# A change to a kernel

A Trainium2 kernel in raw Bass. Each change is traced through the code before it is run; then its result is given, and at the end why.

## The inputs

From the reference program:

~~~python
kernel_name = 'mk_seq_postln_d2_jaxref_r8_3cc907'
~~~

The reference program's inputs, by name, type and shape:

~~~text
L0_attn_x: float32 [4, 512, 128]
L0_attn_w_qkv: float32 [128, 384]
L0_attn_wo: float32 [128, 128]
L0_attn_lambda_q1: float32 [8]
L0_attn_lambda_q2: float32 [8]
L0_attn_lambda_k1: float32 [8]
L0_attn_lambda_k2: float32 [8]
L0_attn_norm_w: float32 [16, 8]
L0_ffn_w_gate: float32 [352, 128]
L0_ffn_w_up: float32 [352, 128]
L0_ffn_w_down: float32 [128, 352]
L1_attn_Wq: float32 [128, 1024]
L1_attn_bq: float32 [1024]
L1_attn_Wk: float32 [128, 256]
L1_attn_bk: float32 [256]
L1_attn_Wv: float32 [128, 256]
L1_attn_bv: float32 [256]
L1_attn_Wo: float32 [1024, 128]
L1_attn_bo: float32 [128]
L1_ffn_Wr: float32 [128, 8]
L1_ffn_br: float32 [8]
L1_ffn_ln_g: float32 [128]
L1_ffn_ln_b: float32 [128]
L1_ffn_W1: float32 [8, 128, 512]
L1_ffn_b1: float32 [8, 512]
L1_ffn_W2: float32 [8, 512, 128]
L1_ffn_b2: float32 [8, 128]
~~~

## The kernel

This version passes the check below. Parts that the changes do not touch are left out, as marked.

~~~python
from contextlib import ExitStack
import concourse.bass as bass
from concourse import mybir
ALU = mybir.AluOpType
ACT = mybir.ActivationFunctionType
AX = mybir.AxisListType.X
F32 = mybir.dt.float32
BF16 = mybir.dt.bfloat16
U32 = mybir.dt.uint32
P = 128
BATCH, T, E = 4, 512, 128
NT = T // P
A_LEAD = 13
H0, HD0 = 16, 8
NG = 8
HF = 4
# ... lines 17 to 21 left out
RMS_EPS = 1e-6
# ... lines 23 to 31 left out
LN_EPS = 1e-5
# ... lines 33 to 37 left out
NORMS = ("norm1", "experts", "att0", "ffn0", "moe")
TURNS = ("router", "experts", "ffn0", "att1")
EXPERTS = ((0, 1, 2), (3, 4), (5, 6), (7, 8))
def counts(names, first):
    return {name: i + 1 for i, name in enumerate(n for n in names if not (first and n in ("norm1", "router", "experts", "moe")))}
def build(nc, x, w_qkv, wo, lq1, lq2, lk1, lk2, norm_w, w_gate, w_up, w_down,
# ... lines 44 to 46 left out
    parts_dram = nc.dram_tensor("qk_parts", (2, 3, P, T), BF16, kind="Internal").ap()
    with ExitStack() as ctx:
        def sb(name, shape, dt=F32):
            return ctx.enter_context(nc.sbuf_tensor(name, shape, dt))
        row_signals = []
        def sem(name):
            return ctx.enter_context(nc.semaphore(name))
        def sig(name):
            row_signals.append(sem(name))
            return row_signals[-1]
        cst = sb("cst", [P, P + HF + 1 + NE])
        ident, jmask = cst[:, 0:P], cst[:, P:P + HF]
        rot_sign, rank = cst[:, P + HF:P + HF + 1], cst[:, P + HF + 1:]
        bmask = sb("bmask", [P, 3, P], BF16)
# ... lines 61 to 67 stand in the diff
        lam_s = sb("lam_s", [P, 4])
        lam = sb("lam", [P, 1])
        nw_sb = sb("nw_sb", [P, P])
        wgT = sb("wgT", [P, 2, FF0])
        wdT = sb("wdT", [P, 3, E])
        wq_sb = sb("wq_sb", [P, 2, NQ * D1])
        wk_sb = sb("wk_sb", [P, 2, NKV, 2, D1])
        wv_sb = sb("wv_sb", [P, NKV * D1])
        wo1_sb = sb("wo1_sb", [P, 8, E])
        bqk = sb("bqk", [P, 2, 12])
        bv_sb = sb("bv_sb", [P, NKV * D1])
        bo_sb = sb("bo_sb", [P, E])
# ... lines 80 to 83 left out
        w2_sb = sb("w2_sb", [P, NE, FF1 // P, E])
        b1_sb = sb("b1_sb", [P, NE, FF1 // P])
        b2_sb = sb("b2_sb", [NE, E])
        XN = sb("XN", [P, NT, E])
        XP = sb("XP", [P, NT, E])
        xnT = sb("xnT", [P, T])
        X = sb("X", [P, NT, E])
        Z = sb("Z", [P, NT, E])
# ... lines 92 to 98 stand in the diff
        kpad = KPAD[:, :].rearrange("p (g j n) -> p g j n", g=NG, j=HF)
        prob0 = PROB[:, 0:2 * HF * 2 * T].rearrange("p (s j k n) -> p s j k n", s=2, j=HF, k=2)
        prob1 = PROB[:, :].rearrange("p (s h n) -> p s h n", s=2, h=4)
        qst = SH[:, 0:2048].bitcast(BF16).rearrange("p (g n) -> p g n", g=NG)
        kst = SH[:, 2048:4096].bitcast(BF16).rearrange("p (g n) -> p g n", g=NG)
        split = SH[:, 0:1536].bitcast(BF16).rearrange("p (c s n) -> p c s n", c=2, s=3)
        osb = SH[:, 5632:6144]
        rem = SH[:, 1536:2560].rearrange("p (c n) -> p c n", c=2)
# ... lines 107 to 112 left out
        oall = SH2[:, 0:1152].rearrange("p (g j d) -> p g j d", j=HF, d=HD0 + 1)
        rs = SH2[:, 1152:1280].rearrange("p (g j) -> p g j", j=HF)
        od = SH2[:, 1280:2304].rearrange("p (u g h d) -> p u g h d", u=2, h=2, d=HD0)
        rms = SH2[:, 2304:2432].rearrange("p (u g) -> p u g", u=2)
        on = SH2[:, 2432:2944].rearrange("p (d h q) -> p d h q", h=H0, q=NT)
# ... lines 118 to 147 left out
        setup_pool = sem("setup_pool")
# ... lines 149 to 170 left out
        mparts_ready = sig("mparts_ready")
        mtp_ready = sig("mtp_ready")
        mrow_ready = sig("mrow_ready")
        av0_done = sig("av0_done")
        o0_out = sig("o0_out")
        o0_tp = sig("o0_tp")
        o0_kept = sig("o0_kept")
        ms_ready = sig("ms_ready")
        rms_ready = sig("rms_ready")
# ... lines 180 to 186 stand in the diff
        silu_done = sig("silu_done")
        hid_done = sig("hid_done")
        hq_ready = sig("hq_ready")
        htp_ready = sig("htp_ready")
        hT_ready = sig("hT_ready")
        proj1 = sig("proj1")
        rope_ready = sig("rope_ready")
        qk_ready = sig("qk_ready")
# ... lines 195 to 211 left out
        att1_sum = sig("att1_sum")
# ... lines 213 to 226 left out
        def _(sp):
# ... lines 228 to 232 left out
            for i, v in enumerate((lq1, lk1, lq2, lk2)):
                ffn_loads.append((lam_in[:, i], bcast(v, HD0)))
            ffn_loads.append((nw_sb[:, :], bcast(norm_w, P)))
            qk_loads = [(wq_sb[:, 0], Wq), (wk_in[:, :], Wk)]
            loads = [
                (wo0_sb[:, :], wo), (rope_sb[:, :, :], rope),
                (wv_sb[:, :], Wv), (wo1_sb[:, :, :], Wo.rearrange("(c p) n -> p c n", p=P)),
                (bv_sb[:, :], bcast(bv, NKV * D1)), (bo_sb[:, :], bcast(bo, E)),
# ... lines 241 to 264 left out
            def load_terms():
                for c, (dst, part) in enumerate(((kst, K_PART), (qst, Q_PART))):
                    for t in range(NTERM):
                        src = parts_dram[1 - c, part[t]].rearrange("(g r) n -> r g n", g=NG)
                        sp.dma_start(dst[16 * t:16 * t + 16], src).then_inc(terms_in, 16)
            def give_out(row, n):
                sp.wait_ge(ln_done, n)
                sp.dma_start(out_rows[bass.ds(row, 1)].rearrange("a p t e -> (a p) t e"), XP[:, :, :]).then_inc(row_out, 16)
            late = [terms_in, kst_edge, keys_ready, mparts_ready, mrow_ready, max1_in, s1_ready, exp1_done, av1_done,
                    oT_ready, y_ready, ln_done, row_out, dve_order, pool_order]
# ... lines 275 to 284 left out
            def body(row, first, last):
                norm = counts(NORMS, first)
                for g in range(NG):
# ... lines 288 to 290 left out
                if not last:
                    sp.wait_ge(ln_done, norm["att0"])
# ... lines 293 to 295 left out
                for g in range(NKV):
                    sp.wait_ge(mrow_ready, NG + g + 1)
# ... lines 298 to 300 left out
                if not first:
                    give_out(row - 1, norm["moe"])
# ... lines 303 to 306 left out
            for dst, src in ((cst[:, 0:P], const[:, 0:P]), (cst[:, P:], const[:, 3 * P:]), (wqkv_sb[:, :], w_qkv)):
                sp.dma_start(dst, src).then_inc(first_in, 16)
            fetch(0)
            sp.wait_ge(setup_pool, 2)
            for dst, src in ffn_loads:
                sp.dma_start(dst, src, allow_slow_non_contiguous=True).then_inc(ffn_in, 16)
            for dst, src in qk_loads:
                sp.dma_start(dst, src, allow_slow_non_contiguous=True).then_inc(qk_in, 16)
# ... lines 315 to 317 left out
            for dst, src in loads:
                sp.dma_start(dst, src, allow_slow_non_contiguous=True).then_inc(weights_in, 16)
# ... lines 320 to 325 left out
                body(row, False, False)
            body(BATCH - 1, False, True)
            give_out(BATCH - 1, 3)
            sp.wait_ge(row_out, 16)
        @block.gpsimd
        def _(pool):
            for i in range(2):
                pool.memset(w_in[96:128, 384 * i + 256:384 * i + 384], 0.0).then_inc(setup_pool, 1)
# ... lines 334 to 345 stand in the diff
                pool.wait_ge(row_opened[0], 1)
                pool.sem_clear(row_opened[0])
                own[0] = 0
            own = [0]
            def step(ins):
                ins.then_inc(pool_order, 1)
# ... lines 352 to 357 stand in the diff
                    step(pool.tensor_copy(split[:, c, 1], rem[:, c]))
                    settle()
                    pool.tensor_tensor(split[:, c, 2], rem[:, c], split[:, c, 1], ALU.subtract).then_inc(parts_ready, 1)
            def clear_terms():
                pool.wait_ge(parts_ready, 2)
                pool.wait_ge(parts_out, 32)
                step(pool.memset(kst[96:128], 0.0))
                settle()
# ... lines 366 to 369 left out
            def body(first, last):
                def max_parts(i, mdone, upto):
                    pool.wait_ge(mdone, upto)
                    if i:
                        pool.wait_ge(mparts_ready, i)
# ... lines 375 to 377 left out
                    if i >= NG:
                        pool.wait_ge(lse_ready, i - NG + 1)
                        step(pool.tensor_tensor(lsum[:, i % 2, 0], m, lsum[:, i % 2, 1], ALU.subtract))
                        settle()
                        m = lsum[:, i % 2, 0]
                    part = [mparts[:, i % 2, 16 * s:16 * s + 16] for s in range(3)]
                    step(pool.tensor_copy(part[0], m))
                    settle()
                    step(pool.tensor_tensor(mrem[:, :], m, part[0], ALU.subtract))
                    settle()
# ... lines 388 to 399 stand in the diff
                pool.memset(k1[64:128, :, 0], 0.0).then_inc(k1_zero, 1)
                pool.wait_ge(k1_zero, 1)
                if not last:
                    split_next()
                for g in range(NKV):
                    max_parts(NG + g, max1_done, 16 * (g + 1))
                    if not last and g == 0:
                        pool.wait_ge(mparts_ready, NG + 1)
                        clear_terms()
                next_row(mparts_ready, NG + NKV)
            split_next()
            clear_terms()
            next_row(kst_edge, 1)
            body(True, False)
# ... lines 414 to 419 stand in the diff
                dve.wait_ge(done, n)
                dve.sem_inc(row_ended, 1)
                dve.wait_ge(row_opened[1], 1)
                dve.sem_clear(row_opened[1])
                own[0] = 0
            own = [0]
            def step(ins):
                ins.then_inc(dve_order, 1)
                own[0] += 1
            def settle():
                dve.wait_ge(dve_order, own[0])
            def rest_of_next():
                for c in range(2):
                    dve.wait_ge(hi_ready, c + 1)
                    dve.tensor_tensor(rem[:, c], ps[:, 6 + c, :], split[:, c, 0], ALU.subtract).then_inc(rem_ready, 1)
            def values_of_next():
                dve.wait_ge(proj0, 3)
                dve.tensor_copy(v0[:, :, :, 0:HD0], ps[:, 6, :].rearrange("p (t h d) -> p t h d", t=NT, h=H0)).then_inc(v0_ready, 1)
            def keys_of_next(groups):
                dve.wait_ge(terms_in, 16 * 2 * NTERM)
                dve.wait_ge(kst_edge, 1)
                for g in groups:
                    for j in range(HF):
                        dve.tensor_scalar(kpad[:, g, j, :], kst[:, g], jmask[:, j:j + 1], None, ALU.mult).then_inc(keys_ready, 1)
# ... lines 444 to 449 left out
            def quantise(src, n, step, settle):
# ... lines 451 to 453 left out
                wide = lambda t: t.rearrange("p (b a) -> p b a", a=1).broadcast_to([P, nb, QB])
                a, c = qa[:, 0:n], qn[:, 0:n]
                step(dve.tensor_reduce(s, blk(src), AX, ALU.max, apply_absolute_value=True)); settle()
                step(dve.tensor_scalar(s, s, 1.0 / 6.0, 1e-12, ALU.mult, ALU.max)); settle()
                step(dve.reciprocal(r, s)); settle()
                step(dve.tensor_scalar(r, r, 1.0 - 2.0 ** -24, None, ALU.mult)); settle()
                step(dve.tensor_tensor(blk(a), blk(src), wide(r), ALU.mult)); settle()
                step(dve.tensor_scalar(c.bitcast(U32), a.bitcast(U32), EXPONENT, None, ALU.bitwise_and)); settle()
                step(dve.tensor_scalar(c, c, 1.0, 1.5 * 2.0 ** 22, ALU.max, ALU.mult)); settle()
# ... lines 463 to 469 stand in the diff
            dve.wait_ge(ffn_in, 16 * n_loads[0])
            setup(dve.tensor_copy(bmask[:, 0], ident))
            setup(dve.tensor_copy(bmask[:, 1:3], masks_in.rearrange("p (a n) -> p a n", a=2)))
            for i in range(2):
                setup(dve.tensor_tensor(lam_w[:, i], lam_in[:, 2 * i], lam_in[:, 2 * i + 1], ALU.mult))
            settle_setup()
            setup(dve.tensor_reduce(lam_s[:, 0:2], lam_w[:, :, :], AX, ALU.add))
# ... lines 477 to 479 left out
            setup(dve.scalar_tensor_tensor(lam[:, :], lam_s[:, 2:3], LAMBDA_INIT, lam_s[:, 3:4], ALU.add, ALU.subtract))
            setup(dve.tensor_scalar(nw_sb[:, :], nw_sb[:, :], 1.0 - LAMBDA_INIT, None, ALU.mult))
# ... lines 482 to 486 left out
            setup(dve.tensor_scalar(wq_sb[:, 0], wq_sb[:, 0], D1 ** -0.5, None, ALU.mult))
            setup(dve.tensor_scalar(bqk[:, :, 0:8], bqk[:, :, 0:8], D1 ** -0.5, None, ALU.mult))
            settle_setup()
            setup(dve.tensor_scalar(wq_h[:, 1, :, 0], wq_h[:, 0, :, 1], -1.0, None, ALU.mult))
            setup(dve.tensor_copy(wq_h[:, 1, :, 1], wq_h[:, 0, :, 0]))
            wk_h = wk_in[:, :].rearrange("p (g a d) -> p g a d", a=2, d=D1 // 2)
            for i in range(2):
                to = wk_sb[:, :, :, i, :].rearrange("p u g (a d) -> p u g a d", a=2)
                setup(dve.tensor_copy(to[:, 0], wk_h))
                setup(dve.tensor_scalar(to[:, 1, :, 0], wk_h[:, :, 1], -1.0, None, ALU.mult))
                setup(dve.tensor_copy(to[:, 1, :, 1], wk_h[:, :, 0]))
            setup(dve.tensor_scalar(bqk[:, 1], bqk[:, 1], rot_sign, None, ALU.mult))
            keys_of_next(range(NG))
            settle_setup()
            lam_ready[0] = lam_at
            wide = lambda t: t.rearrange("p (t a) -> p t a", a=1).broadcast_to([P, NT, E])
            each = lambda t: t.rearrange("p (t a) -> p t a", a=1).broadcast_to([P, NT, NE])
            every = lambda t: t.rearrange("p (a n) -> p a n", a=1).broadcast_to([P, NT, NE])
            tiles = lambda bank: ps[:, bank, :].rearrange("p (t n) -> p t n", t=NT)
            def centre(src):
                for t in range(NT):
                    step(dve.bn_stats(bn[:, t], src[:, t]))
                settle()
                for t in range(NT):
                    ins = dve.bn_aggr(mv[:, t], bn[:, t])
                    if t < NT - 1:
# ... lines 513 to 522 stand in the diff
            def layer_norm(n, x_, base, dst, extra=()):
                step(dve.tensor_tensor(Z[:, :, :], x_[:, :, :], base, ALU.add)); settle()
                for e in extra:
                    step(dve.tensor_tensor(Z[:, :, :], Z[:, :, :], e, ALU.add)); settle()
                centre(Z)
                scale(n, Z, dst)
            L, EX, IS, OH, OG = (rt[:, i] for i in range(5))
            top, se, gate, mw = (rs1[:, i] for i in range(4))
# ... lines 531 to 537 stand in the diff
                step(dve.tensor_reduce(top, L, AX, ALU.max)); settle()
                step(dve.tensor_tensor(IS, L, each(top), ALU.is_equal))
                dve.tensor_tensor(OG, L, each(top), ALU.subtract).then_inc(lc_ready, 1); settle()
                step(dve.tensor_tensor(IS, IS, every(rank), ALU.mult)); settle()
                step(dve.tensor_reduce(mw, IS, AX, ALU.max)); settle()
                step(dve.tensor_tensor(OH, IS, each(mw), ALU.is_equal)); settle()
            def router_gate():
                dve.wait_ge(le_ready, 1)
# ... lines 546 to 554 stand in the diff
                for e in steps:
                    if e == 0:
                        continue
                    d = e - 1
                    dve.wait_ge(oh_ready, 1)
                    dve.wait_ge(down_ready, d + 1)
                    for t in range(NT):
                        src, g = ps[:, 2 + d % 2, t * P:(t + 1) * P], OG[:, t, d:d + 1]
                        if d == 0:
                            ins = dve.tensor_scalar(acc[:, t], src, g, None, ALU.mult)
                        else:
                            ins = dve.scalar_tensor_tensor(acc[:, t], src, g, acc[:, t], ALU.mult, ALU.add)
                        ins.then_inc(comb_done, 1)
                    dve.wait_ge(comb_done, NT * (d + 1))
            def sum_experts():
                dve.wait_ge(bias2_ready, 1)
                step(dve.tensor_tensor(Z[:, :, :], XP[:, :, :], tiles(2), ALU.add)); settle()
# ... lines 572 to 580 stand in the diff
                if not first:
                    sum_att1()
                for s in range(-4, 18):
                    for c in range(4):
                        a = HF * s + c + A_LEAD
                        if 0 <= a < HF * 2 * NG:
                            ga = a // 8
                            for u in range(2):
                                r = 2 * a + u
                                dve.wait_ge(a0_ready, r + 1)
                                if r % 16 == 0 and ga >= 2:
                                    dve.wait_ge(mparts_ready, ga - 1)
# ... lines 593 to 599 left out
                        if c == 3 and s % 2 == 1 and s >= 3:
                            g = (s - 3) // 2
                            dve.wait_ge(o0_tp, g + 1)
                            src = ps[:, 7, :].rearrange("p (q j r) -> p q j r", q=NT, j=HF)[:, :, :, 0:HD0 + 1]
                            dve.tensor_copy(oall[:, NT * g:NT * g + NT], src).then_inc(o0_kept, 1)
                    if not first:
                        if s == -4:
# ... lines 607 to 614 stand in the diff
                            router_gate()
# ... lines 616 to 626 stand in the diff
                    step(dve.tensor_tensor(od[:, u], oall[:, :, u::2, 0:HD0], w, ALU.mult))
                settle()
                step(dve.tensor_tensor(od[:, 0], od[:, 0], od[:, 1], ALU.subtract)); settle()
# ... lines 630 to 637 stand in the diff
                for q in range(NT):
                    dst = on[:, :, :, q].rearrange("p d (g h) -> p g h d", h=2)
                    dve.tensor_tensor(dst, o4[:, q], nw_sb[:, :].rearrange("p (g h d) -> p g h d", h=2, d=HD0), ALU.mult).then_inc(on_ready, 1)
                if not first:
                    combine(EXPERTS[0])
                dve.wait_ge(y_ready, 1)
                layer_norm(norm["att0"], XN, tiles(4), X[:, :, :])
                dve.wait_ge(ln_done, norm["att0"])
                quantise(X[:, :, :].rearrange("p t n -> p (t n)"), T, step, settle)
                settle()
                dve.tensor_copy(xq.rearrange("p t n -> p (t n)"), qa[:, 0:T]).then_inc(xq_ready, 1)
                if not first:
                    combine(EXPERTS[1])
                for t in range(NT):
                    dve.wait_ge(silu_done, t + 1)
                    dve.tensor_tensor(hid[:, t], hact[:, t], ps[:, 4 + 2 * (t % 2) + 1, 0:FF0], ALU.mult).then_inc(hid_done, 1)
# ... lines 654 to 657 left out
                if not first:
                    combine(EXPERTS[2])
                dve.wait_ge(y_ready, 2)
                layer_norm(norm["ffn0"], X, tiles(6), X[:, :, :])
                if not first:
                    dve.wait_ge(ln_done, norm["ffn0"])
                    combine(EXPERTS[3])
                    sum_experts()
                bvw = bv_sb[:, :].rearrange("p (a n) -> p a n", a=1).broadcast_to([P, 2, NKV * D1])
                for i in range(2):
                    dve.wait_ge(proj1, 1 + i)
                    dve.tensor_tensor(v1[:, 2 * i:2 * i + 2], ps[:, 4 + i, :].rearrange("p (t n) -> p t n", t=2),
                                           bvw, ALU.add).then_inc(v1_ready, 1)
                def rope_products(i):
# ... lines 672 to 675 left out
                    for u in range(2):
                        dve.scalar_tensor_tensor(ropeT[:, i % 2, u], ps[:, 2 * (i % 2) + u, :], bqk[:, u, c:c + 1],
                                                      rope_sb[:, u], ALU.add, ALU.mult).then_inc(rope_ready, 1)
                def rope_sum(i):
# ... lines 680 to 682 left out
                        if d < 8:
                            dve.tensor_tensor(qT[:, d], a, r, ALU.add).then_inc(qk_ready, 1)
                        else:
                            g = d - 8
                            step(dve.tensor_tensor(k1[0:64, g, 0], a[0:64], r[0:64], ALU.add))
                            settle()
                            dve.tensor_tensor(k1[64:128, g, 1], a[64:128], r[64:128], ALU.add).then_inc(qk_ready, 1)
# ... lines 690 to 692 left out
                def maxima(ga):
                    if ga >= 1:
                        dve.wait_ge(mparts_ready, NG + ga - 1)
                    else:
                        dve.wait_ge(mparts_ready, NG)
# ... lines 698 to 703 left out
                for i in range(QK_EARLY):
# ... lines 705 to 707 left out
                    if not first and i == 1:
                        centre(Z)
# ... lines 710 to 718 left out
                for s in range(NKV + 1):
                    if s < NKV:
                        dve.wait_ge(mtp_ready, NG + s + 1)
                        if s == 0:
                            dve.wait_ge(max0_in, 16 * NG)
# ... lines 724 to 729 left out
                            rope_sum(i)
                    if s >= 2:
                        keep_o1(2 * s - 3)
                    if s + 1 < NKV:
                        maxima(s + 1)
                    if s >= 1:
                        keep_o1(2 * s - 2)
                    if s == NKV:
# ... lines 738 to 746 stand in the diff
                    next_row(keys_ready, HF * NG)
            next_row(keys_ready, HF * NG)
            body(True, False)
            with dve.Fori(1, BATCH - 1):
                body(False, False)
            body(False, True)
            sum_att1()
            centre(Z)
# ... lines 755 to 764 stand in the diff
            centre(Z)
            scale(3, Z, XP)
        @block.scalar
        def _(act):
            def next_row(done, n):
                act.wait_ge(done, n)
                act.sem_inc(row_ended, 1)
                act.wait_ge(row_opened[2], 1)
                act.sem_clear(row_opened[2])
            def turn_next():
                act.wait_ge(tpose_n, 1)
                act.copy(xnT[:, :], ps[:, 7, :]).then_inc(xTn_ready, 1)
            def high_of_next():
# ... lines 778 to 786 stand in the diff
            EX, OG = rt[:, 1], rt[:, 4]
            def hidden(steps):
                for e in steps:
                    if e == NE:
                        continue
                    for f in range(4):
                        act.wait_ge(up_ready, 4 * e + f + 1)
                        if e >= 2:
                            act.wait_ge(down_ready, e - 1)
                        act.activation(hE[:, e % 2, f], ps[:, f % 2, :], ACT.Relu, bias=b1_sb[:, e, f:f + 1]).then_inc(relu_done, 1)
            def body(first, last):
                norm, turn = counts(NORMS, first), counts(TURNS, first)
# ... lines 799 to 805 left out
                for n in range(16):
                    for c in range(HF):
                        if c == 0 and n >= 2:
                            act.wait_ge(av0_done, n - 1)
                        for k in range(2):
                            q = 8 * n + 2 * c + k
                            act.wait_ge(s0_ready, q + 1)
                            act.activation(prob0[:, n % 2, c, k], ps[:, q % 3, :], ACT.Exp,
# ... lines 814 to 835 stand in the diff
                for t in range(NT):
                    act.wait_ge(gu_ready, t + 1)
                    act.activation(hact[:, t], ps[:, 4 + 2 * (t % 2), 0:FF0], ACT.Silu).then_inc(silu_done, 1)
                if not first:
                    hidden(EXPERTS[2])
                for t in range(NT):
                    act.wait_ge(htp_ready, t + 1)
                    bank = 4 + t % 2
                    act.copy(hT[:, t, 0:2, :], ps[:, bank, 0:256].rearrange("p (c n) -> p c n", c=2)).then_inc(hT_ready, 1)
# ... lines 845 to 859 stand in the diff
                        if s + 1 < NKV:
                            for i in range(*A1_TILES[c]):
                                r = 16 * (s + 1) + i
                                act.wait_ge(max1_done, r + 1)
                                if i == 0 and s >= 1:
                                    act.wait_ge(mparts_ready, NG + s)
                                tile = ps[:, A1_BANK[r % 3], 0:P * (i % 4 + 1)]
                                act.activation(tile, tile, ACT.Exp, bias=mx[:, (s + 1) % 2, i:i + 1],
# ... lines 868 to 873 left out
                        q = 5 * s + c
                        act.wait_ge(s1_ready, q + 1)
                        if c == 0 and s >= 2:
                            act.wait_ge(av1_done, 2 * (s - 1))
                        src = ps[:, 2 * (q % 2):2 * (q % 2) + 2, :]
                        if c < 4:
                            dst = prob1[:, s % 2, c, 0:1024].rearrange("p (k n) -> p k n", k=2)
                        else:
# ... lines 882 to 887 stand in the diff
            act.activation(lam_s[:, 2:4], lam_s[:, 0:2], ACT.Exp).then_inc(setup_act, 1)
            for i in range(3):
                act.wait_ge(setup_pe, i + 1)
                if i < 2:
                    act.copy(wgT[:, i, :], ps[:, i, 0:FF0]).then_inc(setup_act, 1)
                else:
                    act.copy(wdT[:, 0:2, :], ps[:, 2, 0:256].rearrange("p (c n) -> p c n", c=2)).then_inc(setup_act, 1)
                    act.copy(wdT[0:96, 2, :], ps[0:96, 2, 256:384]).then_inc(setup_act, 1)
            next_row(setup_act, 5)
            body(True, False)
# ... lines 898 to 909 stand in the diff
                pe.wait_ge(done, n)
                pe.sem_inc(row_ended, 1)
                pe.wait_ge(row_opened[3], 1)
                pe.sem_clear(row_opened[3])
            def turn_next():
                pe.wait_ge(x_in, 16)
                for t in range(NT):
                    ins = pe.transpose(ps[:, 7, P * t:P * (t + 1)], XN[:, t, :], ident)
                ins.then_inc(tpose_n, 1)
            def project_qk_next():
                pe.wait_ge(xTn_ready, 1)
                for c in range(2):
                    pe.matmul(ps[:, 6 + c, :], wqkv_sb[:, c * E:(c + 1) * E], xnT[:, :], start=True, stop=True).then_inc(proj0, 1)
            def project_v_next():
                pe.wait_ge(rem_ready, 1)
                for t in range(NT):
                    ins = pe.matmul(ps[:, 6, P * t:P * (t + 1)], xnT[:, P * t:P * (t + 1)], wqkv_sb[:, 2 * E:], start=True, stop=True)
                ins.then_inc(proj0, 1)
            def transpose_tiles(src, bank=7):
                for t in range(NT):
                    ins = pe.transpose(ps[:, bank, P * t:P * (t + 1)], src[:, t, :], ident)
                ins.then_inc(tpose_x, 1)
            def logits():
                pe.wait_ge(xT_ready, 1)
# ... lines 934 to 942 stand in the diff
                ins.then_inc(ohT_ps, 1)
                pe.wait_ge(xT_ready, 2)
            def experts(steps):
                for e in steps:
                    if e < NE:
                        for f in range(4):
                            if 4 * e + f >= 2:
                                pe.wait_ge(relu_done, 4 * e + f - 1)
# ... lines 951 to 969 left out
            def body(first, last):
                norm, turn = counts(NORMS, first), counts(TURNS, first)
                for s in range(-4, 18):
                    n, m = s, s - 1
                    for c in range(4):
# ... lines 975 to 985 left out
                        if 0 <= a < HF * 2 * NG:
# ... lines 987 to 993 left out
                        if c == 1 and s % 2 == 1 and -1 <= s <= 13:
                            g = (s + 1) // 2
                            pe.wait_ge(mparts_ready, g + 1)
# ... lines 997 to 999 left out
                        if c == 3 and s % 2 == 1 and s >= 3:
                            g = (s - 3) // 2
                            pe.wait_ge(mrow_ready, min(NG, (s + 1) // 2 + 1))
# ... lines 1003 to 1007 left out
                        if 0 <= m < 16 and c in (1, 2):
                            if c == 1:
# ... lines 1010 to 1012 left out
                                if m == 0 and not first:
                                    pe.wait_ge(att1_sum, 1)
                            kt = 2 * (m % 2) + c - 1
                            for j in range(HF):
                                ins = pe.matmul(ps[32 * j:32 * j + 32, 6, :], v0[:, kt, 2 * (m // 2) + j // 2, :],
                                                prob0[:, m % 2, j, c - 1, :], start=(kt == 0), stop=(kt == 3))
                            if c == 2:
                                ins.then_inc(av0_done, 1)
                    if s == 12 and not first:
# ... lines 1022 to 1033 stand in the diff
                    ins = pe.matmul(ps[:, 4, P * t:P * (t + 1)], on[:, 2 * t:2 * t + 2].rearrange("p d h q -> p (d h q)"),
                                    wo0_sb[:, :], start=True, stop=True)
                ins.then_inc(y_ready, 1)
                if not first:
                    experts(EXPERTS[1])
                pe.wait_ge(xq_ready, 1)
                transpose_tiles(xq)
                pe.wait_ge(xT_ready, turn["ffn0"])
# ... lines 1042 to 1047 left out
                if not first:
                    experts(EXPERTS[2])
# ... lines 1050 to 1063 left out
                if not first:
                    experts(EXPERTS[3])
                    experts_bias()
                pe.wait_ge(ln_done, norm["ffn0"])
                transpose_tiles(X)
# ... lines 1069 to 1097 left out
                def scores1(g, h, kt, dst):
                    lo = P * kt
                    pe.matmul(dst, k1[:, g, h % 2, lo:lo + P], qT[:, 2 * g + h // 2, lo:], start=True, stop=False)
                    pe.matmul(dst[:, 0:P], identb, mask_kq, start=False, stop=False)
                    return pe.matmul(dst, ones3[:, :], m1row[:, g % 2, T * h + lo:T * (h + 1)], start=False, stop=True)
                def maxima1(g, i):
# ... lines 1104 to 1107 left out
                    if r % 16 == 0:
                        pe.wait_ge(qk_ready, NKV + 2 * (g + 1))
                        if g >= 1:
                            pe.wait_ge(mrow_ready, NG + g)
                    dst = ps[:, A1_BANK[r % 3], 0:w]
                    pe.matmul(dst, qT[:, 2 * g + h // 2, P * qt:P * (qt + 1)], k1[:, g, h % 2, 0:w], start=True, stop=False)
                    pe.matmul(dst[:, w - P:w], identb, mask_qk, start=False, stop=True).then_inc(a1_ready, 1)
# ... lines 1115 to 1127 left out
                for s in range(NKV + 1):
                    if s < NKV:
                        pe.wait_ge(mparts_ready, NG + s + 1)
                        pe.transpose(ps[:, 4, :].bitcast(BF16)[0:48, 0:P], mparts[:, (NG + s) % 2], identb).then_inc(mtp_ready, 1)
# ... lines 1132 to 1178 left out
                ins = pe.transpose(ps[0:w, 2, P * c:P * (c + 1)], qa[:, 768 + P * c:768 + P * c + w], ident)
            ins.then_inc(setup_pe, 1)
            pe.wait_ge(setup_act, 5)
            next_row(setup_pe, 3)
            body(True, False)
            with pe.Fori(1, BATCH - 1):
                body(False, False)
            body(False, True)
# ... lines 1187 to 1193 stand in the diff
_INS = ["L0_attn_x", "L0_attn_w_qkv", "L0_attn_wo", "L0_attn_lambda_q1", "L0_attn_lambda_q2", "L0_attn_lambda_k1",
        "L0_attn_lambda_k2", "L0_attn_norm_w", "L0_ffn_w_gate", "L0_ffn_w_up", "L0_ffn_w_down", "L1_attn_Wq",
        "L1_attn_bq", "L1_attn_Wk", "L1_attn_bk", "L1_attn_Wv", "L1_attn_bv", "L1_attn_Wo", "L1_attn_bo", "L1_ffn_Wr",
        "L1_ffn_br", "L1_ffn_ln_g", "L1_ffn_ln_b", "L1_ffn_W1", "L1_ffn_b1", "L1_ffn_W2", "L1_ffn_b2"]
def shape_constants(np):
    p = np.arange(P)
    const = np.zeros((P, 3 * P + HF + 1 + NE), np.float32)
    const[:, 0:P] = np.eye(P)
# ... lines 1202 to 1210 left out
def kernel(**inputs):
# ... lines 1212 to 1222 left out
    args.append(nc.dram_tensor("out_0_dram", (BATCH, T, E), F32, kind="ExternalOutput").ap())
# ... lines 1224 to 1226 left out
~~~

## The check

Each version is built for the chip and then run in the instruction-level simulator with its race detector on. The run must end, and the outputs must be finite and agree with the reference within bounds. A version can fail by a data race, a semaphore race, a deadlock, NaN or inf, wrong values, a read of memory that it has not written, or a refusal by the build. The simulator fills memory that was never written with NaN and refuses most reads of bytes that still belong to an earlier tile.

## Change 1, to the kernel above

~~~diff
--- before.py
+++ after.py
@@ -61,7 +61,6 @@
         identb, mask_qk, mask_kq = bmask[:, 0], bmask[:, 1], bmask[:, 2]
         rope_sb = sb("rope_sb", [P, 2, T])
         ones3 = sb("ones3", [P, P], BF16)
-        eps = sb("eps", [P, 2])
         wqkv_sb = sb("wqkv_sb", [P, 3 * E])
         wo0_sb = sb("wo0_sb", [P, E])
         lam_w = sb("lam_w", [P, 2, HD0])
@@ -92,7 +91,7 @@
         xT = sb("xT", [P, T])
         bn = sb("bn", [P, NT, 6])
         mv = sb("mv", [P, NT, 2])
-        st = sb("st", [P, 2, NT])
+        rstd = sb("rstd", [P, NT])
         KPAD = sb("KPAD", [P, NG * HF * T], BF16)
         PROB = sb("PROB", [P, 2 * 4 * PW])
         SH = sb("SH", [P, 6144])
@@ -180,7 +179,7 @@
         on_ready = sig("on_ready")
         y_ready = sig("y_ready")
         var_ready = sig("var_ready")
-        std_ready = sig("std_ready")
+        rstd_ready = sig("rstd_ready")
         ln_done = sig("ln_done")
         xq_ready = sig("xq_ready")
         gu_ready = sig("gu_ready")
@@ -334,12 +333,10 @@
             pool.wait_ge(setup_pool, 2)
             pool.memset(v0[:, :, :, :], 0.0).then_inc(setup_pool, 1)
             pool.memset(ones3[:, :], 0.0).then_inc(setup_pool, 1)
-            pool.memset(eps[:, 0:1], LN_EPS).then_inc(setup_pool, 1)
-            pool.memset(eps[:, 1:2], RMS_EPS).then_inc(setup_pool, 1)
-            pool.wait_ge(setup_pool, 6)
+            pool.wait_ge(setup_pool, 4)
             pool.memset(v0[:, :, :, HD0:HD0 + 1], 1.0).then_inc(setup_pool, 1)
             pool.memset(ones3[0:3, :], 1.0).then_inc(setup_pool, 1)
-            pool.wait_ge(setup_pool, 8)
+            pool.wait_ge(setup_pool, 6)
             def next_row(done, n):
                 pool.wait_ge(done, n)
                 pool.sem_inc(row_ended, 1)
@@ -352,6 +349,10 @@
                 own[0] += 1
             def settle():
                 pool.wait_ge(pool_order, own[0])
+            def inverse_std(n):
+                pool.wait_ge(var_ready, n)
+                pool.tensor_scalar(rstd[:, :], mv[:, :, 1], LN_EPS, -0.5, ALU.add, ALU.pow).then_inc(rstd_ready, 1)
+                pool.wait_ge(rstd_ready, n)
             def split_next():
                 for c in range(2):
                     pool.wait_ge(rem_ready, c + 1)
@@ -388,12 +389,25 @@
                     step(pool.tensor_copy(part[1], mrem[:, :]))
                     settle()
                     pool.tensor_tensor(part[2], mrem[:, :], part[1], ALU.subtract).then_inc(mparts_ready, 1)
+                norm = counts(NORMS, first)
                 for g in range(NG):
                     max_parts(g, max0_done, 16 * (g + 1))
+                    if not first and g == 0:
+                        inverse_std(norm["norm1"])
+                    if not first and g == 7:
+                        inverse_std(norm["experts"])
+                pool.wait_ge(ms_ready, 1)
+                step(pool.tensor_scalar(rms[:, 1], rms[:, 0], 1.0 / HD0, RMS_EPS, ALU.mult, ALU.add))
+                settle()
+                pool.tensor_scalar(rms[:, 1], rms[:, 1], -0.5, None, ALU.pow).then_inc(rms_ready, 1)
+                pool.wait_ge(rms_ready, 1)
+                inverse_std(norm["att0"])
+                inverse_std(norm["ffn0"])
                 if first:
-                    pool.wait_ge(mparts_ready, NG)
                     pool.memset(m1row[:, :, :], 0.0).then_inc(setup_pool, 1)
-                    pool.wait_ge(setup_pool, 9)
+                    pool.wait_ge(setup_pool, 7)
+                else:
+                    inverse_std(norm["moe"])
                 pool.wait_ge(rope_ready, 1)
                 step(pool.memset(k1[0:64, :, 1], 0.0))
                 settle()
@@ -414,6 +428,8 @@
             with pool.Fori(1, BATCH - 1):
                 body(False, False)
             body(False, True)
+            for n in (1, 2, 3):
+                inverse_std(n)
         @block.vector
         def _(dve):
             def next_row(done, n):
@@ -463,7 +479,7 @@
                 step(dve.tensor_tensor(a, a, c, ALU.add)); settle()
                 step(dve.tensor_tensor(a, a, c, ALU.subtract)); settle()
                 step(dve.tensor_tensor(blk(a), blk(a), wide(s), ALU.mult))
-            dve.wait_ge(setup_pool, 8)
+            dve.wait_ge(setup_pool, 6)
             dve.wait_ge(first_in, 48)
             rest_of_next()
             values_of_next()
@@ -513,10 +529,9 @@
                         step(ins)
                 ins.then_inc(var_ready, 1)
             def scale(n, src, dst):
-                dve.wait_ge(std_ready, n)
-                step(dve.reciprocal(st[:, 1], st[:, 0])); settle()
-                for t in range(NT):
-                    ins = dve.tensor_scalar(dst[:, t], src[:, t], mv[:, t, 0:1], st[:, 1, t:t + 1], ALU.subtract, ALU.mult)
+                dve.wait_ge(rstd_ready, n)
+                for t in range(NT):
+                    ins = dve.tensor_scalar(dst[:, t], src[:, t], mv[:, t, 0:1], rstd[:, t:t + 1], ALU.subtract, ALU.mult)
                     if t < NT - 1:
                         step(ins)
                 ins.then_inc(ln_done, 1)
@@ -531,7 +546,6 @@
             def turn_router():
                 dve.wait_ge(tpose_x, 1)
                 dve.tensor_copy(xT[:, :], ps[:, 4, :]).then_inc(xT_ready, 1)
-                centre(XP)
             def router_top():
                 dve.wait_ge(logits_ready, 1)
                 step(dve.tensor_tensor(L, ps[:, 5, 0:NT * NE].rearrange("p (t n) -> p t n", t=NT), every(br_sb[:, :]), ALU.add)); settle()
@@ -546,9 +560,10 @@
                 step(dve.tensor_reduce(se, EX, AX, ALU.add)); settle()
                 step(dve.reciprocal(gate, se)); settle()
                 dve.tensor_tensor(OG, OH, each(gate), ALU.mult).then_inc(oh_ready, 1)
-            def experts_input():
+            def turn_experts_input():
                 dve.wait_ge(tpose_x, 2)
                 dve.tensor_scalar(xnT[:, :], ps[:, 3, :], lng[:, 0:1], lng[:, 1:2], ALU.mult, ALU.add).then_inc(xT_ready, 1)
+            def turn_gates():
                 dve.wait_ge(ohT_ps, 1)
                 dve.tensor_copy(ohT, ps[0:NE, 5, :]).then_inc(ohT_ready, 1)
             def combine(steps):
@@ -572,9 +587,7 @@
                 dve.tensor_tensor(Z[:, :, :], Z[:, :, :], acc, ALU.add).then_inc(moe_sum, 1)
                 dve.wait_ge(moe_sum, 1)
             def sum_att1():
-                bow = bo_sb[:, :].rearrange("p (a n) -> p a n", a=1).broadcast_to([P, NT, E])
-                step(dve.tensor_tensor(Z[:, :, :], X[:, :, :], tiles(6), ALU.add)); settle()
-                dve.tensor_tensor(Z[:, :, :], Z[:, :, :], bow, ALU.add).then_inc(att1_sum, 1)
+                dve.tensor_tensor(Z[:, :, :], X[:, :, :], tiles(6), ALU.add).then_inc(att1_sum, 1)
                 dve.wait_ge(att1_sum, 1)
             def body(first, last):
                 norm = counts(NORMS, first)
@@ -607,8 +620,14 @@
                             centre(Z)
                         if s == 10:
                             scale(norm["norm1"], Z, XP)
+                            dve.wait_ge(ln_done, norm["norm1"])
+                        if s == 12:
+                            centre(XP)
+                        if s == 12:
+                            scale(norm["experts"], XP, Z)
                         if s == 13:
                             turn_router()
+                            turn_experts_input()
                         if s == 14:
                             router_top()
                         if s == 15:
@@ -616,11 +635,9 @@
                 dve.wait_ge(o0_kept, NG)
                 if first:
                     dve.wait_ge(weights_in, 16 * n_loads[2])
-                if not first:
-                    scale(norm["experts"], XP, Z)
                 step(dve.reciprocal(rs[:, :, :], oall[:, :, :, HD0])); settle()
                 if not first:
-                    experts_input()
+                    turn_gates()
                 step(dve.tensor_scalar(rs[:, :, 1::2], rs[:, :, 1::2], lam[:, 0:1], None, ALU.mult)); settle()
                 for u in range(2):
                     w = rs[:, :, u::2].rearrange("p g (h a) -> p g h a", a=1).broadcast_to([P, NG * NT, 2, HD0])
@@ -630,8 +647,7 @@
                 step(dve.tensor_tensor(od[:, 1], od[:, 0], od[:, 0], ALU.mult)); settle()
                 dve.tensor_reduce(rms[:, 0], od[:, 1].rearrange("p g h d -> p (g h) d"), AX, ALU.add).then_inc(ms_ready, 1)
                 dve.wait_ge(rms_ready, 1)
-                step(dve.reciprocal(rms[:, 0], rms[:, 1])); settle()
-                w = rms[:, 0].rearrange("p (g a) -> p g a", a=1).broadcast_to([P, NG * NT * 2, HD0])
+                w = rms[:, 1].rearrange("p (g a) -> p g a", a=1).broadcast_to([P, NG * NT * 2, HD0])
                 o0 = od[:, 0].rearrange("p g h d -> p (g h) d")
                 step(dve.tensor_tensor(o0, o0, w, ALU.mult)); settle()
                 o4 = od[:, 0].rearrange("p (g q) h d -> p q g h d", q=NT)
@@ -738,9 +754,13 @@
                         keep_o1(2 * s - 1)
                     if s == 1 and not first:
                         scale(norm["moe"], Z, XP)
+                    if s == 2:
+                        bow = bo_sb[:, :].rearrange("p (a n) -> p a n", a=1).broadcast_to([P, NT, E])
+                        step(dve.tensor_tensor(X[:, :, :], X[:, :, :], bow, ALU.add))
                     if not last:
                         keys_of_next({0: (), 1: (0, 5, 6), 2: (1, 7), 3: (2,), 4: (3, 4)}[s])
                 dve.wait_ge(oT_ready, 2 * NKV)
+                settle()
                 if last:
                     next_row(oT_ready, 2 * NKV)
                 else:
@@ -755,10 +775,12 @@
             scale(1, Z, XP)
             dve.wait_ge(ln_done, 1)
             turn_router()
+            centre(XP)
             router_top()
             router_gate()
             scale(2, XP, Z)
-            experts_input()
+            turn_experts_input()
+            turn_gates()
             for steps in EXPERTS:
                 combine(steps)
             sum_experts()
@@ -778,9 +800,6 @@
                 for c in range(2):
                     act.wait_ge(proj0, c + 1)
                     act.copy(split[:, c, 0], ps[:, 6 + c, :]).then_inc(hi_ready, 1)
-            def std(n):
-                act.wait_ge(var_ready, n)
-                act.activation(st[:, 0], mv[:, :, 1], ACT.Sqrt, bias=eps[:, 0:1]).then_inc(std_ready, 1)
             def router_exp():
                 act.wait_ge(lc_ready, 1)
                 act.activation(EX, OG, ACT.Exp).then_inc(le_ready, 1)
@@ -814,22 +833,15 @@
                                            scale=float(HD0) ** -0.5).then_inc(exp0_done, 1)
                         if n % 2 == 1 and n >= 3 and c == 0:
                             keep_o((n - 3) // 2)
-                    if n == 0 and not first:
-                        std(norm["norm1"])
                     if n == 15 and not first:
                         router_exp()
-                if not first:
-                    std(norm["experts"])
                 keep_o(NG - 1)
                 if first:
                     act.wait_ge(weights_in, 16 * n_loads[2])
                 if not first:
                     hidden(EXPERTS[0][:1])
-                act.wait_ge(ms_ready, 1)
-                act.activation(rms[:, 1], rms[:, 0], ACT.Sqrt, bias=eps[:, 1:2], scale=1.0 / HD0).then_inc(rms_ready, 1)
                 if not first:
                     hidden(EXPERTS[0][1:] + EXPERTS[1][:1])
-                std(norm["att0"])
                 if not first:
                     hidden(EXPERTS[1][1:])
                 copy_xT(turn["ffn0"])
@@ -845,15 +857,12 @@
                     act.copy(hT[0:96, t, 2, :], ps[0:96, bank, 256:384]).then_inc(hT_ready, 1)
                 if not first:
                     hidden(EXPERTS[3][:1])
-                std(norm["ffn0"])
                 if not first:
                     hidden(EXPERTS[3][1:])
                 copy_xT(turn["att1"])
                 if not last:
                     turn_next()
                     high_of_next()
-                if not first:
-                    std(norm["moe"])
                 act.preload_act_table_set("natural_log_exp_and_others")
                 for s in range(-1, NKV):
                     for c in range(5):
@@ -882,6 +891,7 @@
                             dst, src = prob1[:, s % 2, :, 1024:PW], src.rearrange("p k (h n) -> p (k h) n", h=2)
                         act.activation(dst, src, ACT.Exp).then_inc(exp1_done, 1)
                 next_row(exp1_done, 5 * NKV)
+            act.preload_act_table_set("natural_log_exp_and_others")
             turn_next()
             high_of_next()
             act.wait_ge(setup_dve, lam_ready[0])
@@ -898,12 +908,9 @@
             with act.Fori(1, BATCH - 1):
                 body(False, False)
             body(False, True)
-            std(1)
             router_exp()
-            std(2)
             for steps in EXPERTS:
                 hidden(steps)
-            std(3)
         @block.tensor
         def _(pe):
             def next_row(done, n):
@@ -934,9 +941,7 @@
                 for t in range(NT):
                     ins = pe.matmul(ps[:, 5, NE * t:NE * (t + 1)], xT[:, P * t:P * (t + 1)], wr_sb[:, :], start=True, stop=True)
                 ins.then_inc(logits_ready, 1)
-            def turn_experts_input():
-                pe.wait_ge(ln_done, 2)
-                transpose_tiles(Z, 3)
+            def turn_gates():
                 pe.wait_ge(oh_ready, 1)
                 for t in range(NT):
                     ins = pe.transpose(ps[0:NE, 5, P * t:P * (t + 1)], rt[:, 4, t], ident)
@@ -1022,12 +1027,14 @@
                         pe.wait_ge(max0_done, 16 * NG)
                         pe.wait_ge(ln_done, norm["norm1"])
                         transpose_tiles(XP, 4)
+                        pe.wait_ge(ln_done, norm["experts"])
+                        transpose_tiles(Z, 3)
                     if s == 13 and not first:
                         logits()
                 if first:
                     pe.wait_ge(weights_in, 16 * n_loads[2])
                 if not first:
-                    turn_experts_input()
+                    turn_gates()
                     experts(EXPERTS[0])
                 pe.wait_ge(on_ready, NT)
                 for t in range(NT):
@@ -1187,7 +1194,9 @@
             pe.wait_ge(ln_done, 1)
             transpose_tiles(XP, 4)
             logits()
-            turn_experts_input()
+            pe.wait_ge(ln_done, 2)
+            transpose_tiles(Z, 3)
+            turn_gates()
             for steps in EXPERTS:
                 experts(steps)
             experts_bias()
~~~

### Trace

1. Hunks in order.
- `eps` [P,2] is dropped; `st` [P,2,NT] becomes `rstd` [P,NT]; `std_ready` becomes `rstd_ready`, still through `sig`.
- Pool setup loses two memsets; its `setup_pool` waits go from 6, 8, 9 to 4, 6, 7.
- Pool gains `inverse_std`, the RMS power, and a tail loop over 1, 2, 3.
- DVE: `scale` reads `rstd`; the `setup_pool` wait becomes 6; `centre(XP)` and `scale(experts)` move to s == 12, `turn_experts_input` to s == 13; `turn_gates` is split off.
- `sum_att1` loses the bias; X gets it at s == 2 of attention 1, with a `settle` after `oT_ready`.
- ACT loses every `std` and the RMS Sqrt, and gains one table preload.
- PE: the Z transpose into bank 3 moves to the end of s == 12; `turn_gates` stays; the tail is adapted.

2. `setup_pool` counts. Two `w_in` memsets give 2, `v0` and `ones3` give 4, the two 1.0 memsets give 6, and `m1row` gives 7. The waits are 2, 4, 6 and 7. DVE waits for 6 and SP for 2, so all printed waits are reachable.

3. Are the Pool operations legal and equal in value? `tensor_scalar(rstd, mv[:, :, 1], LN_EPS, -0.5, ALU.add, ALU.pow)` has SBUF operands [P,NT] on both sides, and the GPSIMD rule against PSUM is not touched. It gives (var+eps)^-0.5. RMS is sum/HD0 + RMS_EPS, then power -0.5 after `settle()`. DVE now multiplies by `rms[:, 1]` directly, where it took the reciprocal of a root before. The Trainium skill does not say how exact the power is on Pool; the formulas agree.

4. Norm numbers. For not-first rows norm1=1, experts=2, att0=3, ffn0=4, moe=5; for the first row att0=1, ffn0=2. Pool's order is norm1, experts, RMS, att0, ffn0, moe. DVE's order of `centre` is Z at s == -4, XP at s == 12, then `ms_ready`, att0, ffn0, and Z at i == 1. The orders match. In the first row Pool does RMS, 1, 2, and skips moe. The tail gives 1, 2, 3 on both sides.

5. Does Pool's wait for norm1 block the maxima? It sits after `max_parts(0)`, which needs `max0_done` 16, that is a = 0..7, reached on DVE at s = -2. `centre(Z)` stands at s == -4, earlier. So `var_ready` 1 is already on its way when Pool gets there.

6. Can s == 12 deadlock? PE stops at its end for `ln_done` 2. That needs DVE's `scale` and so `rstd_ready` 2, which Pool gives after `max_parts(7)`. That needs `max0_done` 128. DVE's last a is 63 = 4*12+2+13, at c == 2 of s = 12, before its own `centre(XP)`. For g = 7 DVE waits for `mparts_ready` 6, at s = 10, given. Pool's `mparts` reuse concerns i = 5, whose transpose PE issues at s = 9; even the one for g = 6 is at s = 11. PE has already waited for `max0_done` 128. ACT's exps of n = 12 use scores already issued, and no link leads back to PE's s = 13. The eighth mparts transpose (s = 13, c == 1) needs `mparts_ready` 8, which Pool gives before `inverse_std(experts)`. The chain is open-ended and resolves.

7. DVE at s == 12: XP was written at s == 10 and `dve.wait_ge(ln_done, norm["norm1"])` now stands between, so `centre(XP)` reads landed data. Z, its destination, was last read by that same finished scale. At s == 13, `tpose_x` 1 covers bank 4 and 2 covers bank 3. PE waited for `ln_done` 2 before reading Z.

8. Bank 3 earlier in time: is anyone still in it? Printed scores of attention 0 use `q % 3`, banks 0 to 2; the maxima are finished by `max0_done` 128; o0 uses 6 and 7. The mparts transpose at s == 13 has its bank in lines 997 to 999, left out; bank 4 already holds XP's transpose then, so it is not 4, but bank 3 cannot be excluded from print. The down product for d = 1 writes bank 3 only after `pe.wait_ge(xT_ready, 2)`, which DVE signals on reading bank 3.

9. `xT_ready`: DVE gives 1 and then 2, back to back. PE `logits` waits for 1 and `turn_gates` for 2. Both increments come from DVE's FIFO queue, and ACT's `copy_xT` adds 3 only later. `xnT`, written at s == 13, was last read by the projection in the previous row, before the row barrier.

10. Moving `scale(experts)` ahead of `o0_kept` removes an order between PE's experts and ACT's last exps. Up products go to banks 0 and 1, which ACT read for the exps. PE now waits for `oh_ready`, given by `router_gate` after `le_ready`, and ACT issues `router_exp` after n == 15's exps on a FIFO queue. That still orders them.

11. WAR on `rstd` and `mv`: can Pool overwrite while DVE reads? For 1 to 2, DVE waits for `ln_done` 1. For 2 to 3, DVE waits for `tpose_x` 2, which follows PE's wait for `ln_done` 2. After att0 DVE waits on `ln_done`; after ffn0 either that wait or PE's `ln_done` wait leading to `proj1`. After moe comes the row barrier. `mv` is rewritten only after DVE's `rstd_ready` wait. Closed on each pair.

12. Pool holds back the `k1` zeroing until moe's variance. `centre(Z)` is at i == 1 of the early loop. Does DVE need the zeros before? The rope sums write `k1[0:64, g, 0]` and `k1[64:128, g, 1]`, while Pool zeroes `[0:64, :, 1]` and `[64:128, :, 0]`; the two are disjoint. PE's `maxima1` needs `qk_ready` 6, later than i = 1. Lines 680 to 682 and 705 to 707 are left out, but nothing printed closes a cycle. `split_next` is delayed only behind this.

13. X += bias at s == 2: PE's transpose of X precedes `proj1`, which DVE already awaited. The next reader is `sum_att1` in the following row or tail; every row passes s == 2 once, and the new `settle()` before `next_row` makes the step complete before `dve_order` is reset. `bo_sb` is in `loads`, and DVE waited for `weights_in` in the first row. The sum differs only in rounding order.

14. Clears: `rstd_ready`'s increments are each waited for by Pool itself, and `var_ready`'s and `ms_ready`'s by Pool before it ends its row. The `m1row` memset lost the `mparts_ready` NG wait, yet it comes later in time, and `max_parts(NG)` still waits for `mparts_ready` NG. In the ACT tail `router_exp` still pairs with DVE, and `hidden` with PE.

15. Weighing: no printed line gives a fault. The riskiest new access is PE's early transpose of Z into bank 3; `pe.wait_ge(max0_done, 16 * NG)` and `pe.wait_ge(ln_done, norm["experts"])` close what can be seen, and the hidden bank of the mparts transpose is the remaining doubt. The forecast is a pass.

Verdict before the run: it passes the check (chance of passing: 77 in 100).

### Result

The version was refused by the build.

~~~text
AssertionError: tensor_scalar on nc.gpsimd: op0=pow and op1=bypass must each be one of bypass, add, subtract, mult, max, min, is_equal, is_gt, is_ge, is_le, is_lt, the Pool engine's TENSOR_SCALAR op set (neuron-cc: NCC_IXCG966 "Instruction engine check failed (Pool)"; a bit-vector op pair is a Vector-engine-only form there, NCC_IBIR766). not_equal and the bit-vector ops run on nc.vector.tensor_scalar; divide, pow, mod and abs_max on neither engine's tensor_scalar
  line 1233, in kernel: build(nc, *args)
  line 329, in build: @block.gpsimd
  line 427, in _: body(True, False)
  line 402, in body: pool.tensor_scalar(rms[:, 1], rms[:, 1], -0.5, None, ALU.pow).then_inc(rms_ready, 1)
~~~

## Trying a fix

The message refuses `ALU.pow` in a Pool `tensor_scalar`. Line 402, reached from `body(True, False)` at line 427, is the RMS power with `op0=pow` and `op1=bypass`; it is only the first one met. `inverse_std` uses `ALU.pow` as second operation and has the same fault. Step 3 of the trace compared the formulas and checked the operands, but not the operation set. The message also excludes pow from Vector's `tensor_scalar`, so moving the lines to DVE would fail too. A repair can supply (v + eps)^-0.5 without pow and without the Sqrt that the change removed. The Trainium skill's "ScalarE: Activation LUTs" puts exp and ln in one table set, `natural_log_exp_and_others`, which the change preloads. So ACT computes exp(-0.5 * ln(v + eps)), with a wait between the two. The `eps` tile, its counts and Pool's `mparts_ready` wait must return.

~~~diff
--- before.py
+++ after.py
@@ -62,4 +62,5 @@
         rope_sb = sb("rope_sb", [P, 2, T])
         ones3 = sb("ones3", [P, P], BF16)
+        eps = sb("eps", [P, 2])
         wqkv_sb = sb("wqkv_sb", [P, 3 * E])
         wo0_sb = sb("wo0_sb", [P, E])
@@ -334,8 +335,10 @@
             pool.memset(v0[:, :, :, :], 0.0).then_inc(setup_pool, 1)
             pool.memset(ones3[:, :], 0.0).then_inc(setup_pool, 1)
-            pool.wait_ge(setup_pool, 4)
+            pool.memset(eps[:, 0:1], LN_EPS).then_inc(setup_pool, 1)
+            pool.memset(eps[:, 1:2], RMS_EPS).then_inc(setup_pool, 1)
+            pool.wait_ge(setup_pool, 6)
             pool.memset(v0[:, :, :, HD0:HD0 + 1], 1.0).then_inc(setup_pool, 1)
             pool.memset(ones3[0:3, :], 1.0).then_inc(setup_pool, 1)
-            pool.wait_ge(setup_pool, 6)
+            pool.wait_ge(setup_pool, 8)
             def next_row(done, n):
                 pool.wait_ge(done, n)
@@ -350,8 +353,4 @@
             def settle():
                 pool.wait_ge(pool_order, own[0])
-            def inverse_std(n):
-                pool.wait_ge(var_ready, n)
-                pool.tensor_scalar(rstd[:, :], mv[:, :, 1], LN_EPS, -0.5, ALU.add, ALU.pow).then_inc(rstd_ready, 1)
-                pool.wait_ge(rstd_ready, n)
             def split_next():
                 for c in range(2):
@@ -390,23 +389,10 @@
                     settle()
                     pool.tensor_tensor(part[2], mrem[:, :], part[1], ALU.subtract).then_inc(mparts_ready, 1)
-                norm = counts(NORMS, first)
                 for g in range(NG):
                     max_parts(g, max0_done, 16 * (g + 1))
-                    if not first and g == 0:
-                        inverse_std(norm["norm1"])
-                    if not first and g == 7:
-                        inverse_std(norm["experts"])
-                pool.wait_ge(ms_ready, 1)
-                step(pool.tensor_scalar(rms[:, 1], rms[:, 0], 1.0 / HD0, RMS_EPS, ALU.mult, ALU.add))
-                settle()
-                pool.tensor_scalar(rms[:, 1], rms[:, 1], -0.5, None, ALU.pow).then_inc(rms_ready, 1)
-                pool.wait_ge(rms_ready, 1)
-                inverse_std(norm["att0"])
-                inverse_std(norm["ffn0"])
                 if first:
+                    pool.wait_ge(mparts_ready, NG)
                     pool.memset(m1row[:, :, :], 0.0).then_inc(setup_pool, 1)
-                    pool.wait_ge(setup_pool, 7)
-                else:
-                    inverse_std(norm["moe"])
+                    pool.wait_ge(setup_pool, 9)
                 pool.wait_ge(rope_ready, 1)
                 step(pool.memset(k1[0:64, :, 1], 0.0))
@@ -429,6 +415,4 @@
                 body(False, False)
             body(False, True)
-            for n in (1, 2, 3):
-                inverse_std(n)
         @block.vector
         def _(dve):
@@ -480,5 +464,5 @@
                 step(dve.tensor_tensor(a, a, c, ALU.subtract)); settle()
                 step(dve.tensor_tensor(blk(a), blk(a), wide(s), ALU.mult))
-            dve.wait_ge(setup_pool, 6)
+            dve.wait_ge(setup_pool, 8)
             dve.wait_ge(first_in, 48)
             rest_of_next()
@@ -530,5 +514,5 @@
                 ins.then_inc(var_ready, 1)
             def scale(n, src, dst):
-                dve.wait_ge(rstd_ready, n)
+                dve.wait_ge(rstd_ready, 2 * n)
                 for t in range(NT):
                     ins = dve.tensor_scalar(dst[:, t], src[:, t], mv[:, t, 0:1], rstd[:, t:t + 1], ALU.subtract, ALU.mult)
@@ -647,5 +631,5 @@
                 step(dve.tensor_tensor(od[:, 1], od[:, 0], od[:, 0], ALU.mult)); settle()
                 dve.tensor_reduce(rms[:, 0], od[:, 1].rearrange("p g h d -> p (g h) d"), AX, ALU.add).then_inc(ms_ready, 1)
-                dve.wait_ge(rms_ready, 1)
+                dve.wait_ge(rms_ready, 2)
                 w = rms[:, 1].rearrange("p (g a) -> p g a", a=1).broadcast_to([P, NG * NT * 2, HD0])
                 o0 = od[:, 0].rearrange("p g h d -> p (g h) d")
@@ -801,4 +785,9 @@
                     act.wait_ge(proj0, c + 1)
                     act.copy(split[:, c, 0], ps[:, 6 + c, :]).then_inc(hi_ready, 1)
+            def inverse_std(n):
+                act.wait_ge(var_ready, n)
+                act.activation(rstd[:, :], mv[:, :, 1], ACT.Ln, bias=eps[:, 0:1]).then_inc(rstd_ready, 1)
+                act.wait_ge(rstd_ready, 2 * n - 1)
+                act.activation(rstd[:, :], rstd[:, :], ACT.Exp, scale=-0.5).then_inc(rstd_ready, 1)
             def router_exp():
                 act.wait_ge(lc_ready, 1)
@@ -834,4 +823,8 @@
                         if n % 2 == 1 and n >= 3 and c == 0:
                             keep_o((n - 3) // 2)
+                    if n == 0 and not first:
+                        inverse_std(norm["norm1"])
+                    if n == 12 and not first:
+                        inverse_std(norm["experts"])
                     if n == 15 and not first:
                         router_exp()
@@ -841,6 +834,11 @@
                 if not first:
                     hidden(EXPERTS[0][:1])
+                act.wait_ge(ms_ready, 1)
+                act.activation(rms[:, 1], rms[:, 0], ACT.Ln, bias=eps[:, 1:2], scale=1.0 / HD0).then_inc(rms_ready, 1)
+                act.wait_ge(rms_ready, 1)
+                act.activation(rms[:, 1], rms[:, 1], ACT.Exp, scale=-0.5).then_inc(rms_ready, 1)
                 if not first:
                     hidden(EXPERTS[0][1:] + EXPERTS[1][:1])
+                inverse_std(norm["att0"])
                 if not first:
                     hidden(EXPERTS[1][1:])
@@ -858,4 +856,5 @@
                 if not first:
                     hidden(EXPERTS[3][:1])
+                inverse_std(norm["ffn0"])
                 if not first:
                     hidden(EXPERTS[3][1:])
@@ -865,4 +864,6 @@
                     high_of_next()
                 act.preload_act_table_set("natural_log_exp_and_others")
+                if not first:
+                    inverse_std(norm["moe"])
                 for s in range(-1, NKV):
                     for c in range(5):
@@ -909,7 +910,10 @@
                 body(False, False)
             body(False, True)
+            inverse_std(1)
             router_exp()
+            inverse_std(2)
             for steps in EXPERTS:
                 hidden(steps)
+            inverse_std(3)
         @block.tensor
         def _(pe):
~~~

No pow remains, and each inverse gives two counts: ACT waits for the odd one, DVE for the even one. The experts inverse stands after n == 12, whose scores PE issues before its stop at the end of s == 12, so no printed cycle forms. `setup_pool` again counts 6, 8 and 9. Remaining risks are left-out lines of attention 0, the moved transpose into bank 3, and the precision of the logarithm and exponential. A pass is somewhat more likely than not. Chance of passing: 66 in 100.

The patched version passed the check.

The pass confirms that the two pow calls were the fault, and the patch cures it; it was not run on a chip. It gives up the move to Pool: ACT again serves every inverse. The cause's "The `eps` tile, its counts and Pool's `mparts_ready` wait must return" is too strong: the tile, its counts and `pool.wait_ge(mparts_ready, NG)` were restored as they stood before the change.

## Why change 1 failed

The message alone gives the deciding rule: Pool's `tensor_scalar` takes only a short set of operations, whatever the operands' memory and shape. Before the change nothing could meet it. ACT took the roots with `ACT.Sqrt`, DVE took `dve.reciprocal`, and no printed Pool line used `tensor_scalar`.

On a chip. The build refuses this version, so no program exists and nothing reaches a chip.

The trace in hindsight. Step 3 went wrong. It asked whether the Pool operations are legal and equal in value, then answered for the operands and the formula. The operation itself was never tested against the set that Pool's `tensor_scalar` takes. The step kept a doubt about how exact the power is, and none about whether it exists there.

The printed code gave the warning. `ALU.pow` appears nowhere in the printed parts of the passing kernel, where Pool's arithmetic is `tensor_copy` and `tensor_tensor` with `ALU.subtract`. The change brought in three Pool `tensor_scalar` calls with no printed precedent, two of them with `ALU.pow`, and such a call needs its own check.

Step 15's "no printed line gives a fault" falls with step 3. Its main doubt, the early transpose of Z into bank 3, was misplaced: the patched version keeps that transpose and passes. The semaphore counts in steps 2 and 4 recount correctly.

To carry over. When a change moves arithmetic to Pool's `tensor_scalar`, check op0 and op1 against that instruction's op set on that engine, apart from operand memory, shape and formula. An operation that exists as an `ALU` name need not be legal in every instruction or on every engine.
